# Weight dequantisation moved from VectorE pieces to a DRAM preset plus accumulating DMAs during attention

A Trainium2 kernel in raw Bass, reviewed for correctness before it was run.

## The reference

~~~python
import numpy as np
import jax
import jax.numpy as jnp
def _softmax(x, axis=-1):
    return jax.nn.softmax(x, axis=axis)
def _gelu(x):
    return jax.nn.gelu(x, approximate=True)
def _silu(x):
    return jax.nn.silu(x)
def _sigmoid(x):
    return jax.nn.sigmoid(x)
def _layernorm(x, axis=-1, eps=1e-05):
    m = jnp.mean(x, axis=axis, keepdims=True)
    v = jnp.var(x, axis=axis, keepdims=True)
    return (x - m) / jnp.sqrt(v + eps)
def _scatter_add(tgt, idx, src, axis=0):
    return tgt.at[idx].add(src)
def _segment_sum(src, seg, n):
    return jax.ops.segment_sum(src, seg, n)
kernel_name = 'mk_prb_d1_jaxref_r4_3f738c'
def setup_inputs(seed: int=0):
    np.random.seed(seed)
    _w = jnp.asarray
    def _L0_attn_setup():
        import jax, jax.numpy as jnp
        import numpy as np
        HIDDEN = 1024
        N_HEADS = 32
        N_KV_HEADS = 8
        HEAD_DIM = HIDDEN // N_HEADS
        N_REP = N_HEADS // N_KV_HEADS
        KV_DIM = N_KV_HEADS * HEAD_DIM
        def _kaiming_uniform(key, out_f, in_f):
            bound = 1.0 / np.sqrt(in_f)
            return jax.random.uniform(key, (out_f, in_f), jnp.float32, -bound, bound)
        def bitnet_linear(x, weight, scale_param):
            s = jnp.maximum(jnp.mean(jnp.abs(weight), axis=1), 1e-08)
            binary_w = jnp.sign(weight / s[:, None])
            y = jnp.einsum('bsi,oi->bso', x, binary_w)
            y = y * (s * scale_param)[None, None, :]
            return jnp.nan_to_num(y, nan=0.0, posinf=1000000.0, neginf=-1000000.0)
        key = jax.random.key(seed)
        ks = jax.random.split(key, 5)
        return {'hidden_states': jax.random.normal(ks[0], (1, 512, HIDDEN), jnp.float32), 'q_weight': _kaiming_uniform(ks[1], HIDDEN, HIDDEN), 'q_scale': jnp.ones((HIDDEN,), jnp.float32), 'k_weight': _kaiming_uniform(ks[2], KV_DIM, HIDDEN), 'k_scale': jnp.ones((KV_DIM,), jnp.float32), 'v_weight': _kaiming_uniform(ks[3], KV_DIM, HIDDEN), 'v_scale': jnp.ones((KV_DIM,), jnp.float32), 'o_weight': _kaiming_uniform(ks[4], HIDDEN, HIDDEN), 'o_scale': jnp.ones((HIDDEN,), jnp.float32)}
    _L0_attn_in = _L0_attn_setup()
    def _L0_ffn_setup():
        import jax, jax.numpy as jnp
        import numpy as np
        GROUP_SIZE = 128
        def dequantize(imatrix, scales, zeros, group_size, out_dtype):
            rs = jnp.repeat(scales, group_size, axis=0)
            rz = jnp.repeat(zeros, group_size, axis=0)
            return ((imatrix.astype(rs.dtype) - rz.astype(rs.dtype)) * rs).astype(out_dtype)
        key = jax.random.key(seed)
        ks = jax.random.split(key, 10)
        H, I, G = (1024, 3584, GROUP_SIZE)
        B, S = (4, 512)
        x = jax.random.normal(ks[0], (B, S, H), dtype=jnp.float32)
        gate_w = jax.random.randint(ks[1], (H, I), 0, 16, dtype=jnp.int32)
        gate_z = jax.random.randint(ks[2], (H // G, I), 0, 16, dtype=jnp.int32)
        gate_s = jax.random.uniform(ks[3], (H // G, I), dtype=jnp.float32) * 0.01
        up_w = jax.random.randint(ks[4], (H, I), 0, 16, dtype=jnp.int32)
        up_z = jax.random.randint(ks[5], (H // G, I), 0, 16, dtype=jnp.int32)
        up_s = jax.random.uniform(ks[6], (H // G, I), dtype=jnp.float32) * 0.01
        down_w = jax.random.randint(ks[7], (I, H), 0, 16, dtype=jnp.int32)
        down_z = jax.random.randint(ks[8], (I // G, H), 0, 16, dtype=jnp.int32)
        down_s = jax.random.uniform(ks[9], (I // G, H), dtype=jnp.float32) * 0.01
        return {'x': x, 'gate_w': gate_w, 'gate_z': gate_z, 'gate_s': gate_s, 'up_w': up_w, 'up_z': up_z, 'up_s': up_s, 'down_w': down_w, 'down_z': down_z, 'down_s': down_s}
    _L0_ffn_in = _L0_ffn_setup()
    _d = {'L0_attn_hidden_states': _L0_attn_in['hidden_states'], 'L0_attn_q_weight': _L0_attn_in['q_weight'], 'L0_attn_q_scale': _L0_attn_in['q_scale'], 'L0_attn_k_weight': _L0_attn_in['k_weight'], 'L0_attn_k_scale': _L0_attn_in['k_scale'], 'L0_attn_v_weight': _L0_attn_in['v_weight'], 'L0_attn_v_scale': _L0_attn_in['v_scale'], 'L0_attn_o_weight': _L0_attn_in['o_weight'], 'L0_attn_o_scale': _L0_attn_in['o_scale'], 'L0_ffn_gate_w': _L0_ffn_in['gate_w'], 'L0_ffn_gate_z': _L0_ffn_in['gate_z'], 'L0_ffn_gate_s': _L0_ffn_in['gate_s'], 'L0_ffn_up_w': _L0_ffn_in['up_w'], 'L0_ffn_up_z': _L0_ffn_in['up_z'], 'L0_ffn_up_s': _L0_ffn_in['up_s'], 'L0_ffn_down_w': _L0_ffn_in['down_w'], 'L0_ffn_down_z': _L0_ffn_in['down_z'], 'L0_ffn_down_s': _L0_ffn_in['down_s']}
    _x0 = _d['L0_attn_hidden_states']
    _d['L0_attn_hidden_states'] = jax.random.normal(jax.random.fold_in(jax.random.key(seed), 1), (2, 1024, 1024), dtype=_x0.dtype)
    del _x0
    return _d
def reference(L0_attn_hidden_states, L0_attn_q_weight, L0_attn_q_scale, L0_attn_k_weight, L0_attn_k_scale, L0_attn_v_weight, L0_attn_v_scale, L0_attn_o_weight, L0_attn_o_scale, L0_ffn_gate_w, L0_ffn_gate_z, L0_ffn_gate_s, L0_ffn_up_w, L0_ffn_up_z, L0_ffn_up_s, L0_ffn_down_w, L0_ffn_down_z, L0_ffn_down_s):
    def _L0_attn_ref(hidden_states, q_weight, q_scale, k_weight, k_scale, v_weight, v_scale, o_weight, o_scale):
        import jax, jax.numpy as jnp
        import numpy as np
        HIDDEN = 1024
        N_HEADS = 32
        N_KV_HEADS = 8
        HEAD_DIM = HIDDEN // N_HEADS
        N_REP = N_HEADS // N_KV_HEADS
        KV_DIM = N_KV_HEADS * HEAD_DIM
        def _kaiming_uniform(key, out_f, in_f):
            bound = 1.0 / np.sqrt(in_f)
            return jax.random.uniform(key, (out_f, in_f), jnp.float32, -bound, bound)
        def bitnet_linear(x, weight, scale_param):
            s = jnp.maximum(jnp.mean(jnp.abs(weight), axis=1), 1e-08)
            binary_w = jnp.sign(weight / s[:, None])
            y = jnp.einsum('bsi,oi->bso', x, binary_w)
            y = y * (s * scale_param)[None, None, :]
            return jnp.nan_to_num(y, nan=0.0, posinf=1000000.0, neginf=-1000000.0)
        b, s, _ = hidden_states.shape
        q = bitnet_linear(hidden_states, q_weight, q_scale)
        k = bitnet_linear(hidden_states, k_weight, k_scale)
        v = bitnet_linear(hidden_states, v_weight, v_scale)
        q = q.reshape(b, s, N_HEADS, HEAD_DIM).transpose(0, 2, 1, 3)
        k = k.reshape(b, s, N_KV_HEADS, HEAD_DIM).transpose(0, 2, 1, 3)
        v = v.reshape(b, s, N_KV_HEADS, HEAD_DIM).transpose(0, 2, 1, 3)
        k = jnp.repeat(k, N_REP, axis=1)
        v = jnp.repeat(v, N_REP, axis=1)
        scores = jnp.einsum('bhqd,bhkd->bhqk', q, k) / np.sqrt(HEAD_DIM)
        attn = jax.nn.softmax(scores, axis=-1)
        out = jnp.einsum('bhqk,bhkd->bhqd', attn, v)
        out = out.transpose(0, 2, 1, 3).reshape(b, s, HIDDEN)
        return bitnet_linear(out, o_weight, o_scale)
    def _L0_ffn_ref(x, gate_w, gate_z, gate_s, up_w, up_z, up_s, down_w, down_z, down_s):
        import jax, jax.numpy as jnp
        import numpy as np
        GROUP_SIZE = 128
        def dequantize(imatrix, scales, zeros, group_size, out_dtype):
            rs = jnp.repeat(scales, group_size, axis=0)
            rz = jnp.repeat(zeros, group_size, axis=0)
            return ((imatrix.astype(rs.dtype) - rz.astype(rs.dtype)) * rs).astype(out_dtype)
        dt = x.dtype
        gate_proj = dequantize(gate_w, gate_s, gate_z, GROUP_SIZE, dt)
        up_proj = dequantize(up_w, up_s, up_z, GROUP_SIZE, dt)
        down_proj = dequantize(down_w, down_s, down_z, GROUP_SIZE, dt)
        gate = jax.nn.silu(jnp.dot(x, gate_proj))
        up = jnp.dot(x, up_proj)
        return jnp.dot(gate * up, down_proj)
    x = L0_attn_hidden_states
    xn = _layernorm(x, axis=-1)
    x = x + _L0_attn_ref(xn, L0_attn_q_weight, L0_attn_q_scale, L0_attn_k_weight, L0_attn_k_scale, L0_attn_v_weight, L0_attn_v_scale, L0_attn_o_weight, L0_attn_o_scale) + _L0_ffn_ref(xn, L0_ffn_gate_w, L0_ffn_gate_z, L0_ffn_gate_s, L0_ffn_up_w, L0_ffn_up_z, L0_ffn_up_s, L0_ffn_down_w, L0_ffn_down_z, L0_ffn_down_s)
    return x
_drawn_inputs = setup_inputs
def setup_inputs(seed=0):
    import zlib
    import numpy as np
    out = dict(_drawn_inputs(seed))
    spreads = {'L0_attn_q_scale': (1.0, 0.6),
     'L0_attn_k_scale': (1.0, 0.6),
     'L0_attn_v_scale': (1.0, 0.6),
     'L0_attn_o_scale': (1.0, 0.6)}
    factors = {'L0_attn_q_weight': 8.0,
     'L0_attn_k_weight': 8.0,
     'L0_attn_v_weight': 8.0,
     'L0_attn_o_weight': 8.0}
    for name, (base, spread) in spreads.items():
        noise = np.random.default_rng([zlib.crc32(name.encode()), seed]).standard_normal(out[name].shape)
        drawn = base * np.exp(spread * noise) if base else spread * noise
        out[name] = jnp.asarray(drawn.astype(out[name].dtype))
    for name, factor in factors.items():
        out[name] = (out[name] * factor).astype(out[name].dtype)
    return out
~~~

## The kernel before

This version passed the check below.

Parts that the change does not touch are left out, as marked.

~~~python
import concourse.bass as bass
from concourse import mybir
from contextlib import ExitStack
P = 128
T, H = 2048, 1024
S = 1024
KT = H // P
I = 3584
IT = I // P
PAIRS = IT // 2
D = 32
FQ, FK = 8, 2
NC = T // 512
NX = T // P
EPS = 1e-5
FMAX = 3.4028234663852886e38
XS = 256.0
QB = 4096.0
MU = 16384.0
UNITS, STEPS = 32, 512
LEAD = 25
PIECES = 6 * IT
HALVES = 2
RING = 4
FLOOR = 2.0 ** -60
RMAX = bass.bass_isa.ReduceOp.max
def round_of(u, kt):
    return 8 * u + kt
def duo_of(u, j, hp):
    return 8 * u + 2 * j + hp
GU_VISITS = 8 * IT
DN_VISITS = 2 * 2 * IT
HALF_VISITS = GU_VISITS + DN_VISITS
TURNS = (1, 2)
# ... lines 35 to 38 left out
DN_BLOCKS = 2 * (IT // 4)
HALF_BLOCKS = IT + DN_BLOCKS
# ... lines 41 to 62 left out
def layer_kernel(nc, x, wq, sq, wk, sk, wv, sv, wo, so, gw, gz, gs, uw, uz, us, dw, dz, ds, out, zscr, wscr, yscr, kscr, vscr, rscr):
    f32, f16, i32 = mybir.dt.float32, mybir.dt.float16, mybir.dt.int32
    ALU = mybir.AluOpType
    ACT = mybir.ActivationFunctionType
    AX = mybir.AxisListType.X
    add, sub, mult, amin, amax, iseq = ALU.add, ALU.subtract, ALU.mult, ALU.min, ALU.max, ALU.is_equal
    ctx = ExitStack()
    with ctx:
        def sb(name, shape, dt=f32):
            return ctx.enter_context(nc.sbuf_tensor(name, shape, dt))
        def sem(name):
            return ctx.enter_context(nc.semaphore(name))
# ... lines 75 to 77 left out
        zone_b = zone[:, 64 * 256:139 * 256]
        def view(zone, kb, words, dt=f32):
            v = zone[:, kb * 256:kb * 256 + words]
            return v if dt == f32 else v.bitcast(dt)
        xs = view(zone_a, 0, 16384).rearrange("p (n c) -> p n c", n=NX)
        znat = view(zone_b, 12, 3072, i32)[0:IT, :]
        zf16 = view(zone_b, 24, 1536, f16)[0:IT, :]
        bn = view(zone_b, 30, NX * 12).rearrange("p (n c) -> p n c", n=NX)
        wT = view(zone_b, 32, 6144, f16).rearrange("p (k c) -> p k c", k=KT)
# ... lines 87 to 92 left out
        rv2 = view(zone_b, 64, 1024).rearrange("p (n c) -> p n c", n=2)
        fin = view(zone_b, 68, 512, i32)
        qz = view(zone_a, 0, 16384, f16).rearrange("p (g h c) -> p g h c", g=16, h=2)
        vz = view(zone_b, 0, 4096).rearrange("p (g k d) -> p g k d", g=16, k=8)
        kz = view(zone_b, 16, 4096, f16).rearrange("p (n h c) -> p n h c", n=4, h=2)
        prob = view(zone_b, 0, 8192).rearrange("p (n c) -> p n c", n=8)
        qst = view(zone_b, 32, 3072, f16).rearrange("p (n h c) -> p n h c", n=3, h=4)
        kst = view(zone_b, 44, 1024, f16).rearrange("p (n c) -> p n c", n=2)
        vst = view(zone_b, 48, 512).rearrange("p (n k d) -> p n k d", n=2, k=8)
        num = view(zone_b, 56, 1024).rearrange("p (n c) -> p n c", n=2)
        den = view(zone_b, 60, 1024).rearrange("p (n c) -> p n c", n=2)
        duo = [view(zone_b, kb, 1024) for kb in (52, 64, 68)]
        wst = [view(zone_b, kb, 512, i32) for kb in (50, 72)]
        zone_d = zone_b[:, 74 * 256:75 * 256]
        mxs = zone_d[:, 0:64].rearrange("p (n h c) -> p n h c", n=2, h=2)
        mhl = zone_d[:, 64:80].bitcast(f16)
        ones = zone_d[:, 80:112]
        dcp = zone_d[:, 112:144].rearrange("p (n c) -> p n c", n=2)
        woT = view(zone_b, 32, 4096, f16).rearrange("p (k c) -> p k c", k=KT)
        woraw = view(zone_b, 48, 2048).rearrange("p (n c) -> p n c", n=2)
        wosg = view(zone_b, 64, 1024, f16).rearrange("p (n c) -> p n c", n=2)
        yo2 = view(zone_b, 64, 1024).rearrange("p (n c) -> p n c", n=2)
        fino = view(zone_b, 68, 1024, i32).rearrange("p (n c) -> p n c", n=2)
        ro = view(zone_b, 0, 2048).rearrange("p (n c) -> p n c", n=4)
        snat_g = view(zone_b, 0, 1024)[0:IT, :].rearrange("t (g c) -> t g c", g=KT)
# ... lines 118 to 132 left out
        zone_c = sb("zone_c", [P, 736])
        zst = zone_c[:, 0:512].bitcast(f16).rearrange("p (n c) -> p n c", n=2)
        mrow = zone_c[:, 512:640].bitcast(f16).rearrange("p (n c) -> p n c", n=2)
        tab = zone_c[:, 0:IT * 16].rearrange("p (t m g) -> p t m g", t=IT, m=2)
# ... lines 137 to 149 left out
        dinv = view(zone_b, 14, 224).rearrange("p (t o) -> p t o", t=IT)
        few = view(zone_b, 15, 448, i32)
        flo = view(zone_b, 17, 64)
        own = view(zone_b, 18, 64)
        ps = ctx.enter_context(nc.psum_tensor("ps", [P, 8, 512], f32))
        def bank16(b):
            return ps[:, b, :].bitcast(f16)
        names = """x_in0 x_in1 x_in2 x_in3 w_in0 w_in1 par_in snat_in znat_in z_out ident sgn_done abs_done wT_pe wT_out
            stat_ok std_ok norm_ok xc_ok xp_ok h_ok l_ok xh_pe xl_pe xh_out xl_out snat_pe z_ok pmx_ok pmr_ok
            cm_ok cmr_ok fac_ok chain
            qkv_pe y_ok r_ok h2_ok lq_ok vr_ok v_pe v_out
            kv_out q_in0 q_in1 q_in2 m_in0 m_in1 m_in2 k_in0 k_in1 v_in0 v_in1 const_ok
            s_pe max_ok mhl_ok m_pe mrow_ok st_pe exp_ok pv_pe dn_pe sum_ok ev_ok evd_ok
            dc_in0 dc_in1 rc_ok rs_out rb_in0 rb_in1 mu_ok oh_ok ol_ok
            piece_in0 piece_in1 sub_ok wz_out0 wz_out1 wgu_in0 wgu_in1 wd_in evb_ok
            wo_in0 wo_in1 wosgn_ok woabs_ok woT_pe woT_out co_ok o_pe yo_ok ro_ok acc_ok
            y_out0 y_out1 y_out2 y_out3 wr_in0 wr_in1 wr_in2 wr_in3
            first_pe second_pe act_ok dve_ok hi_ok lo_ok add_ok y_in0 y_in1 y_in2 y_in3 xr_in0 xr_in1 turn_pe turn_ok out_ok""".split()
        s = {n: sem(n) for n in names}
        WSRC = [(wq, i * P) for i in range(FQ)] + [(wk, i * P) for i in range(FK)] + [(wv, i * P) for i in range(FK)]
        NW = len(WSRC)
        QKV = [10, 11] + list(range(10))
        block = ctx.enter_context(nc.Block())
        @block.sync
        def _(sp):
            w_sem = [s["w_in0"], s["w_in1"]]
            def load_x(bt):
# ... lines 177 to 179 left out
            def load_w(k):
                if k >= 2:
                    sp.wait_ge(s["sgn_done"], k - 1)
                    sp.wait_ge(s["abs_done"], k - 1)
                src, w0 = WSRC[k]
                sp.dma_start(wraw[:, k % 2, :], src[w0:w0 + P, :]).then_inc(w_sem[k % 2], 16)
            load_x(0)
            load_w(0)
# ... lines 188 to 195 left out
            for m, zsrc in enumerate((gz, uz)):
                sp.dma_start(znat[:, m * 1024:(m + 1) * 1024].rearrange("t (g c) -> t g c", g=KT),
                             zsrc.rearrange("g (t c) -> t g c", c=P)).then_inc(s["znat_in"], 16)
            sp.dma_start(znat[:, 2048:3072], dz).then_inc(s["znat_in"], 16)
            for k in range(6, 9):
                load_w(k)
            load_x(3)
            for k in range(9, NW):
                load_w(k)
            sp.wait_ge(s["z_ok"], 1)
            sp.dma_start(zscr.rearrange("t m c -> t (m c)"), zf16).then_inc(s["z_out"], 16)
            def load_q(u):
                g, c0, buf = u // 2, 512 * (u % 2), u % 3
# ... lines 209 to 237 left out
            def spread_inverse(u):
                sp.wait_ge(s["rs_out"], 16 * (u + 1))
                for h in range(4):
                    sp.dma_start(den[32 * h:32 * h + 32, u % 2, :], rscr[u, 512 * h:512 * h + 512].partition_broadcast(32)
                                 ).then_inc(s[f"rb_in{u % 2}"], 16)
            sp.wait_ge(s["lq_ok"], 20 + 1)
# ... lines 244 to 247 left out
            sp.wait_ge(s["kv_out"], 32)
            load_k(0)
            load_q(0)
            load_q(1)
            load_v(0)
            load_q(2)
            load_k(1)
            sp.wait_ge(s["lq_ok"], 40 + 1)
            sp.wait_ge(s["h2_ok"], 40)
            sp.wait_ge(s["v_out"], 8)
            store_kv(1)
            load_m(0)
            def load_piece(p):
                t, m, j = p // 6, p % 6 // 2, p % 2
                if m < 2:
                    src = (gw, uw)[m].rearrange("(g p) i -> p g i", p=P)[:, 4 * j:4 * j + 4, t * P:(t + 1) * P]
                    dst = wst[j].rearrange("p (g c) -> p g c", g=4)
                else:
                    src, dst = dw[t * P:(t + 1) * P, j * 512:(j + 1) * 512], wst[j]
                sp.dma_start(dst, src).then_inc(s[f"piece_in{j}"], 16)
                sp.dma_start(zst[:, j, :], zscr[t, m, j * 512:(j + 1) * 512].partition_broadcast(P)
                             ).then_inc(s[f"piece_in{j}"], 16)
            def store_piece(p):
                t, m, j = p // 6, p % 6 // 2, p % 2
                sp.dma_start(wscr[t, m, :, j * 512:(j + 1) * 512], zst[:, j, :]).then_inc(s[f"wz_out{j}"], 16)
            sp.wait_ge(s["z_out"], 16)
            load_piece(0)
            load_piece(1)
            for e in range(STEPS):
                u, k = e // 16, e % 16
                if e % 3 == 0 and e // 3 < PIECES:
                    sp.wait_ge(s["sub_ok"], e // 3 + 1)
                    store_piece(e // 3)
                if e % 3 == 2 and e // 3 + 2 < PIECES:
                    sp.wait_ge(s[f"wz_out{e // 3 % 2}"], 16 * (e // 6 + 1))
                    load_piece(e // 3 + 2)
                if u % 2 == 0 and k == 2 and u + 2 < UNITS:
                    if u:
                        sp.wait_ge(s["pv_pe"], round_of(u, 0))
                    load_v(u // 2 + 1)
                if k == 7 and u:
                    compact_sums(u - 1)
                if k == 8 and u + 1 < UNITS:
                    load_m(u + 1)
                if k == 13 and u:
                    store_inverse(u - 1)
                if k == 15 and u:
                    spread_inverse(u - 1)
                if k == 14 and u + 3 < UNITS:
                    sp.wait_ge(s["st_pe"], 16 * u + 16)
                    load_q(u + 3)
                    if u % 2 == 1:
                        if u == 11:
                            sp.wait_ge(s["kv_out"], 64)
                        load_k(u // 2 + 2)
            compact_sums(UNITS - 1)
            sp.wait_ge(s["pv_pe"], 8 * UNITS)
            sp.wait_ge(s["dn_pe"], 4 * UNITS)
            sp.wait_ge(s["sub_ok"], PIECES)
            sp.dma_start(snat_g, gs.rearrange("g (t c) -> t g c", c=P)).then_inc(s["snat_in"], 16)
            sp.dma_start(snat_u, us.rearrange("g (t c) -> t g c", c=P)).then_inc(s["snat_in"], 16)
            sp.dma_start(snat_d, ds).then_inc(s["snat_in"], 16)
            wo_sem = [s["wo_in0"], s["wo_in1"]]
            for i in range(FQ):
                if i == 2:
                    store_inverse(UNITS - 1)
                    spread_inverse(UNITS - 1)
                if i >= 2:
                    sp.wait_ge(s["wosgn_ok"], i - 1)
                    sp.wait_ge(s["woabs_ok"], i - 1)
                sp.dma_start(woraw[:, i % 2, :], wo[i * P:(i + 1) * P, :]).then_inc(wo_sem[i % 2], 16)
            def load_block(k):
                hf, j, buf = k // HALF_BLOCKS, k % HALF_BLOCKS, k % RING
                if j < IT:
                    src = wscr[j, 0:2, :, :].rearrange("m p c -> p m c")
                    dst = ring[:, buf, :].rearrange("p (m c) -> p m c", m=2)
                else:
                    oh, q = (j - IT) // (IT // 4), (j - IT) % (IT // 4)
                    src = wscr[4 * q:4 * q + 4, 2, :, 512 * oh:512 * oh + 512].rearrange("t p c -> p t c")
                    dst = ring[:, buf, :].rearrange("p (t c) -> p t c", t=4)
                if k >= RING:
                    sp.wait_ge(s["second_pe"], block_visit(k - RING) + 1)
                sp.dma_start(dst, src).then_inc(s[f"wr_in{buf}"], 16)
            def store_y(ot, m0, b):
                for s2 in range(2):
# ... lines 333 to 335 left out
                                 ro[:, 2 * b + s2, :]).then_inc(s[f"y_out{2 * b + s2}"], 16)
            def load_sums(hf, oh):
                src = yscr[4 * oh:4 * oh + 4, :, hf * S:(hf + 1) * S].rearrange("o p c -> p o c")
                sp.dma_start(sums(hf, oh), src).then_inc(s[f"y_in{2 * hf + oh}"], 16)
            def rows_of(of, hf, n):
                oh, th = n // 2, n % 2
                return of[hf, 512 * th:512 * th + 512, 512 * oh:512 * oh + 512].rearrange("(b p) c -> p b c", p=P)
            def load_rows(hf, n):
                sp.dma_start(rows(hf, n), rows_of(x, hf, n)).then_inc(s[f"xr_in{n % 2}"], 16)
            def store_rows(hf, n):
                sp.wait_ge(s["turn_ok"], 4 * (4 * hf + n) + 4)
                sp.dma_start(rows_of(out, hf, n), rows(hf, n)).then_inc(s["out_ok"], 16)
            for j in range(2):
                sp.wait_ge(s[f"wz_out{j}"], 16 * (PIECES // 2))
            sp.wait_ge(s["woT_pe"], FQ)
            sp.wait_ge(s["woabs_ok"], FQ)
            load_block(0)
            load_block(1)
            for b in range(2):
                if b == 1:
                    sp.wait_ge(s["ol_ok"], UNITS)
                    load_block(2)
                    load_block(3)
                with sp.Fori(0, FQ) as ot:
                    store_y(ot, ot * 2 + 16 * b, b)
            for j in range(4):
# ... lines 362 to 391 left out
            sp.wait_ge(s["out_ok"], 16 * 8)
        @block.gpsimd
        def _(pool):
            nc.gpsimd.memset(id32[:], 0.0).then_inc(s["ident"], 1)
            nc.gpsimd.memset(id16[:], 0.0).then_inc(s["ident"], 1)
            pool.wait_ge(s["ident"], 2)
            for m in (id32, id16):
                nc.gpsimd.affine_select(out=m[:], in_=m[:], compare_op=ALU.not_equal, fill=1.0, base=0,
                                        pattern=[[-1, P]], channel_multiplier=1).then_inc(s["ident"], 1)
            for bt in range(4):
                for j in range(2):
                    i = 4 * bt + 2 + j
                    pool.wait_ge(s["norm_ok"], 4 * bt + j + 1)
                    nc.gpsimd.tensor_scalar(xs[:, i, :], xs[:, i, :], 64.0, -64.0, amin, amax).then_inc(s["xp_ok"], 1)
            pool.wait_ge(s["cm_ok"], 1)
            nc.gpsimd.partition_all_reduce(cmr, cm, P, RMAX).then_inc(s["cmr_ok"], 1)
            pool.wait_ge(s["qkv_pe"], 12 * NC)
            pool.wait_ge(s["lq_ok"], 10 * NC + 1)
            nc.gpsimd.memset(kst[96:98, :, :], MU).then_inc(s["const_ok"], 1)
            pool.wait_ge(s["const_ok"], 1)
            nc.gpsimd.memset(ones, 1.0).then_inc(s["const_ok"], 1)
            def add_pair(u, j, hp):
                n, e = duo_of(u, j, hp), 16 * u + 4 * j + hp
                pool.wait_ge(s["exp_ok"], e + 3)
                if n >= 3:
                    pool.wait_ge(s["dn_pe"], (n - 3) // 2 + 1)
                nc.gpsimd.tensor_tensor(duo[n % 3], prob[:, e % 8, :], prob[:, (e + 2) % 8, :], add).then_inc(s["sum_ok"], 1)
            def divide(u):
                pool.wait_ge(s[f"rb_in{u % 2}"], 64 * (u // 2 + 1))
                nc.gpsimd.tensor_tensor(num[:, u % 2, :], num[:, u % 2, :], den[:, u % 2, :], mult).then_inc(s["mu_ok"], 1)
            def tail_of(u):
                pool.wait_ge(s["oh_ok"], u + 1)
                c0 = 512 * (u % 2)
                nc.gpsimd.tensor_tensor(qz[:, u // 2, 1, c0:c0 + 512], num[:, u % 2, :], qz[:, u // 2, 0, c0:c0 + 512], sub
                                        ).then_inc(s["ol_ok"], 1)
            for u in range(UNITS):
                if u >= 2:
                    divide(u - 2)
                for j in range(4):
                    for hp in range(2):
                        add_pair(u, j, hp)
                    if u >= 2 and j == 2:
                        tail_of(u - 2)
            for u in range(UNITS - 2, UNITS):
                divide(u)
                tail_of(u)
            pool.wait_ge(s["pmx_ok"], 1)
            nc.gpsimd.partition_all_reduce(pmr, pmx, P, RMAX).then_inc(s["pmr_ok"], 1)
            pool.wait_ge(s["pmx_ok"], 2)
            nc.gpsimd.partition_all_reduce(pmr2, pmx2, P, RMAX).then_inc(s["pmr_ok"], 1)
            for j in range(4):
                pool.wait_ge(s[f"y_out{j}"], 16 * FQ + 16)
            def split_hidden(hf, t):
                n = IT * hf + t
                pool.wait_ge(s["dve_ok"], gu_visit(hf, t, KT - 1) + 1)
                nc.gpsimd.tensor_copy(hT[:, t, 0, :], sil[:, t % 2, :]).then_inc(s["hi_ok"], 1)
                pool.wait_ge(s["hi_ok"], n + 1)
                nc.gpsimd.tensor_tensor(hT[:, t, 1, :], sil[:, t % 2, :], hT[:, t, 0, :], sub).then_inc(s["lo_ok"], 1)
            def add_attention(hf, oh, s2):
                pool.wait_ge(s["act_ok"], dn_visit(hf, oh, IT - 1, s2) + 1)
                pool.wait_ge(s[f"y_in{2 * hf + oh}"], 16)
                to = sums(hf, oh)[:, 2 * s2, :]
                nc.gpsimd.tensor_tensor(to, to, sil[:, s2, :], add).then_inc(s["add_ok"], 1)
            for hf in range(HALVES):
                for t in range(IT):
                    if hf == 1 and t == 24:
                        pool.wait_ge(s["out_ok"], 16 * 4)
                    split_hidden(hf, t)
                for oh in range(2):
# ... lines 461 to 463 left out
        def _(act):
            A = nc.scalar.activation
# ... lines 466 to 484 left out
            for bt in range(4):
                if bt + 1 < 4:
                    signs(bt + 1)
                for i in range(4 * bt, 4 * bt + 4):
                    if i % 4 == 2 and bt + 1 < 4:
                        deviation(bt + 1)
                    act.wait_ge(s["xc_ok" if i % 4 < 2 else "xp_ok"], 2 * bt + i % 2 + 1)
                    if i >= 2:
                        act.wait_ge(s["xh_pe"], i - 1)
# ... lines 494 to 511 left out
            def head(c, b2, s2, p):
# ... lines 513 to 519 left out
                act.nop(nofuse=True)
                A(dst, src, ACT.Copy, scale=fac[:, k:k + 1]).then_inc(s["h2_ok"], 1)
            with act.Fori(0, 2) as b2:
                act_qkv(b2, 0)
                act_qkv(b2, 1)
            def exp_step(e):
                act.wait_ge(s["st_pe"], e + 1)
                if e >= 8:
                    u, kt = (e - 8) // 16, (e - 8) % 16 // 2
                    act.wait_ge(s["pv_pe"], round_of(u, kt) + 1)
                    act.wait_ge(s["sum_ok"], duo_of(u, kt // 2, e % 2) + 1)
                A(prob[:, e % 8, :].rearrange("p (a c) -> p a c", a=2), ps[:, 2 + 2 * (e % 2):4 + 2 * (e % 2), :],
                  ACT.Exp, scale=gam[:, 0:1]).then_inc(s["exp_ok"], 1)
# ... lines 533 to 618 left out
        def _(dve):
            V = nc.vector
# ... lines 621 to 623 left out
            w_sem = [s["w_in0"], s["w_in1"]]
            def weights(bt):
                for k in range(3 * bt, 3 * bt + 3):
                    dve.wait_ge(w_sem[k % 2], 16 * (k // 2 + 1))
                    V.tensor_reduce(ssum[:, k:k + 1], wraw[:, k % 2, :], AX, add,
                                    apply_absolute_value=True).then_inc(s["abs_done"], 1)
                    dve.wait_ge(s["wT_pe"], k + 1)
                    V.tensor_copy(wT[:, :, k * P:(k + 1) * P],
                                  bank16(k % 2).rearrange("p (k c) -> p k c", k=KT)).then_inc(s["wT_out"], 1)
            def statistics(bt):
# ... lines 634 to 641 left out
                b4 = slice(4 * bt, 4 * bt + 4)
                V.tensor_scalar(ve, mv[:, b4, 1], EPS, None, add).then_inc(s["stat_ok"], 1)
                ch.inc(V.tensor_scalar(fl[:, b4], mv[:, b4, 1], 0.0, 0.0, mult, iseq))
                ch.inc(V.tensor_scalar(mark[:, b4], mv[:, b4, 0], 0.0, None, mult))
                settle()
                ch.inc(V.tensor_scalar(fl[:, b4], fl[:, b4], XS, None, mult))
            def normalise(bt):
                dve.wait_ge(s["std_ok"], bt + 1)
# ... lines 650 to 656 left out
                settle()
                ch.inc(V.tensor_scalar(t4, t4, -0.5, 1.5, mult, add))
                settle()
                ch.inc(V.tensor_tensor(rs, rs, t4, mult))
                settle()
                for j in (2, 3, 0, 1):
                    i = 4 * bt + j
                    V.tensor_scalar(xs[:, i, :], xs[:, i, :], mv[:, i, 0:1], rs[:, j:j + 1], sub, mult
                                    ).then_inc(s["norm_ok"], 1)
                for j in range(2):
# ... lines 667 to 669 left out
            def row_tails(tiles):
                for i in tiles:
# ... lines 672 to 674 left out
                    V.scalar_tensor_tensor(lst[:, i % 2, :], xs[:, i, :], fl[:, i:i + 1], hst[:, i % 2, :],
                                           mult, sub).then_inc(s["l_ok"], 1)
            weights(0)
            statistics(0)
            normalise(0)
            for bt in range(4):
                if bt + 1 < 4:
                    weights(bt + 1)
                    statistics(bt + 1)
                row_tails(range(4 * bt, 4 * bt + 2))
                if bt + 1 < 4:
                    normalise(bt + 1)
                row_tails(range(4 * bt + 2, 4 * bt + 4))
            dve.wait_ge(s["znat_in"], 48)
            V.tensor_copy(zf16, znat).then_inc(s["z_ok"], 1)
            dve.wait_ge(s["par_in"], 64)
            dve.wait_ge(s["abs_done"], NW)
            def channel_scales(a, b):
                ch.inc(V.tensor_scalar(cc[:, a:b], ssum[:, a:b], 1.0 / H, 1e-8, mult, amax))
                settle()
                ch.inc(V.tensor_tensor(cc[:, a:b], cc[:, a:b], spar[:, a:b], mult))
                settle()
                ch.inc(V.tensor_scalar(cc[:, a:b], cc[:, a:b], FMAX, -FMAX, amin, amax))
                settle()
            channel_scales(0, 12)
            ch.inc(V.tensor_scalar(cc[:, 0:12], cc[:, 0:12], 1.0 / XS, None, mult))
            settle()
            for j, (a, b) in enumerate(((0, 8), (8, 10), (10, 12))):
                ins = V.tensor_reduce(cm[:, j:j + 1], cc[:, a:b], AX, amax, apply_absolute_value=True)
                if j < 2:
                    ch.inc(ins)
                else:
                    ins.then_inc(s["cm_ok"], 1)
            dve.wait_ge(s["cmr_ok"], 1)
            ch.inc(V.tensor_scalar(cmr, cmr, 1e-30, None, amax))
            settle()
            ch.inc(V.reciprocal(fac, cmr))
            ch.inc(V.tensor_tensor(gam, cmr[:, 0:1], cmr[:, 1:2], mult))
            settle()
            ch.inc(V.tensor_scalar(gam, gam, (256.0 * 1024.0 / QB) ** 2 / float(D) ** 0.5, None, mult))
            V.tensor_scalar(fac, fac, QB / (256.0 * 1024.0), None, mult).then_inc(s["fac_ok"], 1)
            def guard(y, r, f):
                ch.inc(V.tensor_scalar(r, y, 1e6, -1e6, amin, amax))
# ... lines 718 to 724 left out
            def dve_qkv(b2, s2):
                c = 2 * b2 + s2
                for p in range(12):
                    dve.wait_ge(s["y_ok"], 12 * c + p + 7)
                    dve.wait_ge(s["r_ok"], 12 * c + p + 2)
                    if p >= 2:
                        dve.wait_ge(s["lq_ok"], 10 * c + max(p - 3, 0) + 1)
                    dst = rv2[:, p, :] if p < 2 else r2[:, p % 2, :]
                    guard(y2[:, p % 2, :], dst, fin).then_inc(s["r_ok"], 1)
                    if p < 2:
                        dve.wait_ge(s["r_ok"], 12 * c + p + 3)
                        V.tensor_scalar(dst, dst, fac[:, 2:3], None, mult).then_inc(s["vr_ok"], 1)
                    if p >= 3:
                        tail(c, b2, s2, p - 1)
                    if p == 7:
                        for fv in range(2):
                            dve.wait_ge(s["v_pe"], 2 * c + fv + 1)
                            src = ps[:, 6 + fv, :].rearrange("p (t g d) -> p g t d", t=4, g=4)
                            to = vz[:, bass.ds(b2 * 8 + fv * 4, 4), 4 * s2:4 * s2 + 4, :]
                            dve.nop(nofuse=True)
                            V.tensor_copy(to, src).then_inc(s["v_out"], 1)
                tail(c, b2, s2, 11)
            def tail(c, b2, s2, p):
                f = QKV[p]
                dve.wait_ge(s["h2_ok"], 10 * c + p - 1)
                k = 0 if f < 8 else 1
                z, f0 = (qz, b2 * 8 + f) if f < 8 else (kz, b2 * 2 + (f - 8))
                hd = z[:, bass.ds(f0, 1), 0, s2 * 512:(s2 + 1) * 512].rearrange("p a c -> p (a c)")
                to = z[:, bass.ds(f0, 1), 1, s2 * 512:(s2 + 1) * 512].rearrange("p a c -> p (a c)")
                V.scalar_tensor_tensor(to, r2[:, p % 2, :], fac[:, k:k + 1], hd, mult, sub).then_inc(s["lq_ok"], 1)
            with dve.Fori(0, 2) as b2:
                ch.enter(ch0, b2, 48)
# ... lines 757 to 766 left out
                    V.tensor_reduce(mxs[:, u % 2, half, i % 16:i % 16 + 1], ps[:, half, :], AX, amax).then_inc(s["max_ok"], 1)
            def split_max(u):
                dve.wait_ge(s["max_ok"], 32 * u + 32)
                m = mxs[:, u % 2, 0, :]
                ch.inc(V.tensor_tensor(m, m, mxs[:, u % 2, 1, :], amax))
                settle()
                ch.inc(V.tensor_scalar(mhl[:, 0:16], m, -1.0 / MU, None, mult))
                settle()
                V.scalar_tensor_tensor(mhl[:, 16:32], m, -1.0 / MU, mhl[:, 0:16], mult, sub).then_inc(s["mhl_ok"], 1)
            def copy_rows(u):
                dve.wait_ge(s["m_pe"], u + 1)
                V.tensor_copy(mrow[0:32, u % 2, :], ps[0:32, 7, 0:64].bitcast(f16)).then_inc(s["mrow_ok"], 1)
            def dequantise(p):
                dve.wait_ge(s[f"piece_in{p % 2}"], 32 * (p // 2 + 1))
                V.tensor_tensor(zst[:, p % 2, :], wst[p % 2], zst[:, p % 2, :], sub).then_inc(s["sub_ok"], 1)
            def invert(u):
                dve.wait_ge(s[f"dc_in{u % 2}"], 64 * (u // 2 + 1))
                V.reciprocal(dcp[:, u % 2, :], dcp[:, u % 2, :]).then_inc(s["rc_ok"], 1)
            for i in range(LEAD):
                row_max(i)
                if i == 15:
                    split_max(0)
                if i == 17:
                    copy_rows(0)
            for e in range(STEPS):
                u, k = e // 16, e % 16
                if e + LEAD < STEPS:
                    row_max(e + LEAD)
                if k == 6 and u + 1 < UNITS:
                    split_max(u + 1)
                if k == 7 and u + 1 < UNITS:
                    copy_rows(u + 1)
                if k == 12 and u:
                    invert(u - 1)
                if e % 3 == 0 and e // 3 < PIECES:
                    dequantise(e // 3)
            wo_sem = [s["wo_in0"], s["wo_in1"]]
            def output_magnitude(i):
                dve.wait_ge(wo_sem[i % 2], 16 * (i // 2 + 1))
                V.tensor_reduce(ssum[:, 12 + i:13 + i], woraw[:, i % 2, :], AX, add,
                                apply_absolute_value=True).then_inc(s["woabs_ok"], 1)
            invert(UNITS - 1)
            for i in range(2):
                output_magnitude(i)
            for i in range(FQ):
                if i >= 2:
                    output_magnitude(i)
                dve.wait_ge(s["woT_pe"], i + 1)
                V.tensor_copy(woT[:, :, i * P:(i + 1) * P],
                              bank16(2 + i % 2).rearrange("p (k c) -> p k c", k=KT)).then_inc(s["woT_out"], 1)
            dve.wait_ge(s["woabs_ok"], FQ)
            channel_scales(12, 20)
            ch.inc(V.tensor_scalar(fac[:, 2:3], cmr[:, 2:3], 256.0 * 1024.0 / QB, None, mult))
            settle()
            V.tensor_scalar(cc[:, 12:20], cc[:, 12:20], fac[:, 2:3], None, mult).then_inc(s["co_ok"], 1)
            dve.wait_ge(s["snat_pe"], 1)
            for j in range(2):
                dve.wait_ge(s[f"wz_out{j}"], 16 * (PIECES // 2))
            ch.inc(V.tensor_scalar(tab.rearrange("p t m g -> p m g t"),
                                   ps[:, 6, 0:448].rearrange("p (m g t) -> p m g t", m=2, g=KT), 1.0 / XS, None, mult))
            ch.inc(V.tensor_copy(dtab.rearrange("p t o -> p o t"), ps[:, 7, 0:224].rearrange("p (o t) -> p o t", o=FQ)))
            settle()
            ch.inc(V.tensor_reduce(cmx, tab, AX, amax, apply_absolute_value=True))
            settle()
            V.tensor_copy(pmx, cmx[:, :, 0]).then_inc(s["pmx_ok"], 1)
            V.tensor_copy(pmx2, cmx[:, :, 1]).then_inc(s["pmx_ok"], 1)
            def limited(table, sizes, wide, mask):
                ch.inc(V.scalar_tensor_tensor(sizes, table, -1.0, table, mult, amax))
                settle()
                ch.inc(V.tensor_tensor(mask, sizes, wide, ALU.is_lt))
# ... lines 837 to 843 left out
            ch.inc(V.tensor_scalar(floor, most, FLOOR, 1e-36, mult, amax))
            ch.inc(V.tensor_scalar(kept, most, 0.0, None, ALU.not_equal))
            settle()
            limited(flat, inv.rearrange("p t m g -> p (t m) g"), floor.unsqueeze(2).broadcast_to([P, 56, KT]), few2)
# ... lines 848 to 858 left out
            ch.inc(V.scalar_tensor_tensor(tab[:, :, 1, KT - 1], pmx, 2.0 ** -12, tab[:, :, 1, KT - 1], mult, mult))
            ch.inc(V.tensor_scalar(pmr, pmr, 2.0 ** 12, None, mult))
            settle()
            ch.inc(V.tensor_tensor(dtab, dtab, pmr.unsqueeze(2).broadcast_to([P, IT, FQ]), mult))
# ... lines 863 to 867 left out
            ch.inc(V.tensor_scalar(dfl, dmx, FLOOR, 1e-36, mult, amax))
            ch.inc(V.tensor_scalar(dkept, dmx, 0.0, None, ALU.not_equal))
            settle()
            limited(dtab, dinv, dfl.unsqueeze(1).broadcast_to([P, IT, FQ]), few[:, 0:224].rearrange("p (t o) -> p t o", t=IT))
# ... lines 872 to 892 left out
            def dve_up(hf, t, g):
# ... lines 894 to 896 left out
                if g < KT - 1:
                    V.tensor_scalar(pair, pair, tab[:, t, 1, g:g + 1], None, mult).then_inc(s["dve_ok"], 1)
                else:
                    dve.wait_ge(s["act_ok"], v + 1)
                    h = sil[:, s2, :].rearrange("p (a c) -> p a c", a=2)
                    V.scalar_tensor_tensor(h, pair, tab[:, t, 1, g:g + 1], h, mult, mult).then_inc(s["dve_ok"], 1)
            def dve_down(hf, oh, it, s2):
# ... lines 904 to 906 left out
                if it < IT - 1:
                    V.tensor_scalar(pair, pair, dtab[:, it, o:o + 1], None, mult).then_inc(s["dve_ok"], 1)
                else:
                    dve.wait_ge(s[f"y_in{2 * hf + oh}"], 16)
                    to = sums(hf, oh)[:, 2 * s2 + 1, :].rearrange("p (a c) -> p a c", a=2)
                    V.scalar_tensor_tensor(to, pair, dtab[:, it, o:o + 1], to, mult, add).then_inc(s["dve_ok"], 1)
            def dve_turn(hf, n, s2):
                m, th = 4 * hf + n, n % 2
                dve.wait_ge(s[f"xr_in{n % 2}"], 16 * (n // 2 + 1) if hf == 0 else 16 * 4)
                for b in range(4):
                    i = 8 * hf + 4 * th + b
                    dve.wait_ge(s["turn_pe"], 4 * m + b + 1)
                    V.scalar_tensor_tensor(rows(hf, n)[:, b, :], ps[:, 4 * s2 + b, :], mark[:, i:i + 1], rows(hf, n)[:, b, :],
                                           add, add).then_inc(s["turn_ok"], 1)
            for hf in range(HALVES):
                for j in range(PAIRS):
# ... lines 923 to 935 left out
        def _(pe):
            MM = nc.tensor.matmul
            TR = nc.tensor.transpose
# ... lines 939 to 1154 left out
_INS = ['L0_attn_hidden_states', 'L0_attn_q_weight', 'L0_attn_q_scale', 'L0_attn_k_weight', 'L0_attn_k_scale',
# ... lines 1156 to 1158 left out
def kernel(**inputs):
# ... lines 1160 to 1165 left out
    for name in _INS:
        a = _np.ascontiguousarray(inputs[name])
        arrays[f"in_{name}_dram"] = a
        args.append(nc.dram_tensor(f"in_{name}_dram", a.shape, _mybir.dt.from_np(a.dtype), kind="ExternalInput").ap())
    args.append(nc.dram_tensor("out_0_dram", (2, 1024, 1024), _mybir.dt.float32, kind="ExternalOutput").ap())
    args.append(nc.dram_tensor("zero_points", (28, 3, 1024), _mybir.dt.float16, kind="Internal").ap())
    args.append(nc.dram_tensor("dequantised", (28, 3, 128, 1024), _mybir.dt.float16, kind="Internal").ap())
    args_kv = [nc.dram_tensor("keys", (4, 2, 128, 1024), _mybir.dt.float16, kind="Internal").ap(),
               nc.dram_tensor("values", (16, 128, 256), _mybir.dt.float32, kind="Internal").ap(),
               nc.dram_tensor("inverse_sums", (32, 2048), _mybir.dt.float32, kind="Internal").ap()]
    args.append(nc.dram_tensor("attention", (8, 128, 2048), _mybir.dt.float32, kind="Internal").ap())
# ... lines 1177 to 1180 left out
~~~

## The change

The change takes the subtraction of zero points out of VectorE and out of SBUF. The zero points are negated once when they are cast to fp16. A SyncE DMA then broadcasts each tile's negated row into `wscr`, and a GpSimd DMA with `accum_op=add` adds the int32 weights on top, casting on the way. The 84 tiles are spread over the attention steps, so the FFN weights are ready in DRAM when the block loads begin, without staging buffers or 168 vector instructions.

~~~diff
--- before.py
+++ after.py
@@ -18,9 +18,9 @@
 QB = 4096.0
 MU = 16384.0
 UNITS, STEPS = 32, 512
 LEAD = 25
-PIECES = 6 * IT
+TILES = 3 * IT
 HALVES = 2
 RING = 4
 FLOOR = 2.0 ** -60
 RMAX = bass.bass_isa.ReduceOp.max
@@ -101,9 +101,9 @@
         vst = view(zone_b, 48, 512).rearrange("p (n k d) -> p n k d", n=2, k=8)
         num = view(zone_b, 56, 1024).rearrange("p (n c) -> p n c", n=2)
         den = view(zone_b, 60, 1024).rearrange("p (n c) -> p n c", n=2)
         duo = [view(zone_b, kb, 1024) for kb in (52, 64, 68)]
-        wst = [view(zone_b, kb, 512, i32) for kb in (50, 72)]
+        wst = view(zone_b, 72, 512, i32)
         zone_d = zone_b[:, 74 * 256:75 * 256]
         mxs = zone_d[:, 0:64].rearrange("p (n h c) -> p n h c", n=2, h=2)
         mhl = zone_d[:, 64:80].bitcast(f16)
         ones = zone_d[:, 80:112]
@@ -160,9 +160,9 @@
             qkv_pe y_ok r_ok h2_ok lq_ok vr_ok v_pe v_out
             kv_out q_in0 q_in1 q_in2 m_in0 m_in1 m_in2 k_in0 k_in1 v_in0 v_in1 const_ok
             s_pe max_ok mhl_ok m_pe mrow_ok st_pe exp_ok pv_pe dn_pe sum_ok ev_ok evd_ok
             dc_in0 dc_in1 rc_ok rs_out rb_in0 rb_in1 mu_ok oh_ok ol_ok
-            piece_in0 piece_in1 sub_ok wz_out0 wz_out1 wgu_in0 wgu_in1 wd_in evb_ok
+            preset weights wgu_in0 wgu_in1 wd_in evb_ok
             wo_in0 wo_in1 wosgn_ok woabs_ok woT_pe woT_out co_ok o_pe yo_ok ro_ok acc_ok
             y_out0 y_out1 y_out2 y_out3 wr_in0 wr_in1 wr_in2 wr_in3
             first_pe second_pe act_ok dve_ok hi_ok lo_ok add_ok y_in0 y_in1 y_in2 y_in3 xr_in0 xr_in1 turn_pe turn_ok out_ok""".split()
         s = {n: sem(n) for n in names}
@@ -256,32 +256,16 @@
             sp.wait_ge(s["h2_ok"], 40)
             sp.wait_ge(s["v_out"], 8)
             store_kv(1)
             load_m(0)
-            def load_piece(p):
-                t, m, j = p // 6, p % 6 // 2, p % 2
-                if m < 2:
-                    src = (gw, uw)[m].rearrange("(g p) i -> p g i", p=P)[:, 4 * j:4 * j + 4, t * P:(t + 1) * P]
-                    dst = wst[j].rearrange("p (g c) -> p g c", g=4)
-                else:
-                    src, dst = dw[t * P:(t + 1) * P, j * 512:(j + 1) * 512], wst[j]
-                sp.dma_start(dst, src).then_inc(s[f"piece_in{j}"], 16)
-                sp.dma_start(zst[:, j, :], zscr[t, m, j * 512:(j + 1) * 512].partition_broadcast(P)
-                             ).then_inc(s[f"piece_in{j}"], 16)
-            def store_piece(p):
-                t, m, j = p // 6, p % 6 // 2, p % 2
-                sp.dma_start(wscr[t, m, :, j * 512:(j + 1) * 512], zst[:, j, :]).then_inc(s[f"wz_out{j}"], 16)
+            def preset_weights(n):
+                t, m = n // 3, n % 3
+                sp.dma_start(wscr[t, m, :, :], zscr[t, m, :].partition_broadcast(P)).then_inc(s["preset"], 16)
             sp.wait_ge(s["z_out"], 16)
-            load_piece(0)
-            load_piece(1)
             for e in range(STEPS):
                 u, k = e // 16, e % 16
-                if e % 3 == 0 and e // 3 < PIECES:
-                    sp.wait_ge(s["sub_ok"], e // 3 + 1)
-                    store_piece(e // 3)
-                if e % 3 == 2 and e // 3 + 2 < PIECES:
-                    sp.wait_ge(s[f"wz_out{e // 3 % 2}"], 16 * (e // 6 + 1))
-                    load_piece(e // 3 + 2)
+                if e % 6 == 0 and e // 6 < TILES:
+                    preset_weights(e // 6)
                 if u % 2 == 0 and k == 2 and u + 2 < UNITS:
                     if u:
                         sp.wait_ge(s["pv_pe"], round_of(u, 0))
                     load_v(u // 2 + 1)
@@ -302,9 +286,8 @@
                         load_k(u // 2 + 2)
             compact_sums(UNITS - 1)
             sp.wait_ge(s["pv_pe"], 8 * UNITS)
             sp.wait_ge(s["dn_pe"], 4 * UNITS)
-            sp.wait_ge(s["sub_ok"], PIECES)
             sp.dma_start(snat_g, gs.rearrange("g (t c) -> t g c", c=P)).then_inc(s["snat_in"], 16)
             sp.dma_start(snat_u, us.rearrange("g (t c) -> t g c", c=P)).then_inc(s["snat_in"], 16)
             sp.dma_start(snat_d, ds).then_inc(s["snat_in"], 16)
             wo_sem = [s["wo_in0"], s["wo_in1"]]
@@ -344,10 +327,9 @@
                 sp.dma_start(rows(hf, n), rows_of(x, hf, n)).then_inc(s[f"xr_in{n % 2}"], 16)
             def store_rows(hf, n):
                 sp.wait_ge(s["turn_ok"], 4 * (4 * hf + n) + 4)
                 sp.dma_start(rows_of(out, hf, n), rows(hf, n)).then_inc(s["out_ok"], 16)
-            for j in range(2):
-                sp.wait_ge(s[f"wz_out{j}"], 16 * (PIECES // 2))
+            sp.wait_ge(s["weights"], 16 * TILES)
             sp.wait_ge(s["woT_pe"], FQ)
             sp.wait_ge(s["woabs_ok"], FQ)
             load_block(0)
             load_block(1)
@@ -423,14 +405,26 @@
                 pool.wait_ge(s["oh_ok"], u + 1)
                 c0 = 512 * (u % 2)
                 nc.gpsimd.tensor_tensor(qz[:, u // 2, 1, c0:c0 + 512], num[:, u % 2, :], qz[:, u // 2, 0, c0:c0 + 512], sub
                                         ).then_inc(s["ol_ok"], 1)
+            def add_weights(n):
+                t, m = n // 3, n % 3
+                pool.wait_ge(s["preset"], 16 * (n + 1))
+                if m < 2:
+                    src = (gw, uw)[m].rearrange("(g p) i -> p g i", p=P)[:, :, t * P:(t + 1) * P]
+                    dst = wscr[t, m, :, :].rearrange("p (g c) -> p g c", g=KT)
+                else:
+                    src, dst = dw[t * P:(t + 1) * P, :], wscr[t, m, :, :]
+                nc.gpsimd.dma_start(dst, src, accum_op=add, max_dma_last_dim=4096).then_inc(s["weights"], 16)
             for u in range(UNITS):
                 if u >= 2:
                     divide(u - 2)
                 for j in range(4):
                     for hp in range(2):
                         add_pair(u, j, hp)
+                        n = duo_of(u, j, hp)
+                        if n % 3 == 2 and n // 3 < TILES:
+                            add_weights(n // 3)
                     if u >= 2 and j == 2:
                         tail_of(u - 2)
             for u in range(UNITS - 2, UNITS):
                 divide(u)
@@ -685,9 +679,9 @@
                 if bt + 1 < 4:
                     normalise(bt + 1)
                 row_tails(range(4 * bt + 2, 4 * bt + 4))
             dve.wait_ge(s["znat_in"], 48)
-            V.tensor_copy(zf16, znat).then_inc(s["z_ok"], 1)
+            V.tensor_scalar(zf16, znat, -1.0, None, mult).then_inc(s["z_ok"], 1)
             dve.wait_ge(s["par_in"], 64)
             dve.wait_ge(s["abs_done"], NW)
             def channel_scales(a, b):
                 ch.inc(V.tensor_scalar(cc[:, a:b], ssum[:, a:b], 1.0 / H, 1e-8, mult, amax))
@@ -775,11 +769,8 @@
                 V.scalar_tensor_tensor(mhl[:, 16:32], m, -1.0 / MU, mhl[:, 0:16], mult, sub).then_inc(s["mhl_ok"], 1)
             def copy_rows(u):
                 dve.wait_ge(s["m_pe"], u + 1)
                 V.tensor_copy(mrow[0:32, u % 2, :], ps[0:32, 7, 0:64].bitcast(f16)).then_inc(s["mrow_ok"], 1)
-            def dequantise(p):
-                dve.wait_ge(s[f"piece_in{p % 2}"], 32 * (p // 2 + 1))
-                V.tensor_tensor(zst[:, p % 2, :], wst[p % 2], zst[:, p % 2, :], sub).then_inc(s["sub_ok"], 1)
             def invert(u):
                 dve.wait_ge(s[f"dc_in{u % 2}"], 64 * (u // 2 + 1))
                 V.reciprocal(dcp[:, u % 2, :], dcp[:, u % 2, :]).then_inc(s["rc_ok"], 1)
             for i in range(LEAD):
@@ -797,10 +788,8 @@
                 if k == 7 and u + 1 < UNITS:
                     copy_rows(u + 1)
                 if k == 12 and u:
                     invert(u - 1)
-                if e % 3 == 0 and e // 3 < PIECES:
-                    dequantise(e // 3)
             wo_sem = [s["wo_in0"], s["wo_in1"]]
             def output_magnitude(i):
                 dve.wait_ge(wo_sem[i % 2], 16 * (i // 2 + 1))
                 V.tensor_reduce(ssum[:, 12 + i:13 + i], woraw[:, i % 2, :], AX, add,
@@ -819,10 +808,8 @@
             ch.inc(V.tensor_scalar(fac[:, 2:3], cmr[:, 2:3], 256.0 * 1024.0 / QB, None, mult))
             settle()
             V.tensor_scalar(cc[:, 12:20], cc[:, 12:20], fac[:, 2:3], None, mult).then_inc(s["co_ok"], 1)
             dve.wait_ge(s["snat_pe"], 1)
-            for j in range(2):
-                dve.wait_ge(s[f"wz_out{j}"], 16 * (PIECES // 2))
             ch.inc(V.tensor_scalar(tab.rearrange("p t m g -> p m g t"),
                                    ps[:, 6, 0:448].rearrange("p (m g t) -> p m g t", m=2, g=KT), 1.0 / XS, None, mult))
             ch.inc(V.tensor_copy(dtab.rearrange("p t o -> p o t"), ps[:, 7, 0:224].rearrange("p (o t) -> p o t", o=FQ)))
             settle()
~~~

## The check

The check is the build for the chip, then a run in the instruction-level simulator with its race detector on. The run must end, and the outputs must be finite and agree with the reference within bounds. The ways it can end:

A. it passes
B. a data race: two accesses to the same memory (SBUF, PSUM or DRAM) that nothing orders, a PSUM bank conflict among them
C. a semaphore race: a wait that different increments can meet, or an increment or clear that is not ordered with a wait and can change what the wait sees
D. deadlock or hang: instructions wait on each other for ever, whether the build finds the cycle, the simulator stops, or the run times out
E. NaN or inf turns up in an output or on the way
F. wrong values: finite, but they differ from the reference by more than the check allows
G. a read of memory that was never written or still holds another tile's data, or an access out of bounds
H. the build refuses the kernel: no space, an operand or instruction that the hardware rules do not allow, or a check of the builder such as low-precision accumulation
I. the chip stops the program with an error

## The review, before the run

**Layout and values.** `zscr[t, m, g*128+c]` holds the zero point of group g and column t*128+c. The source `"(g p) i -> p g i"` sliced to `t*P:(t+1)*P` is [p, g, c], and the destination is `wscr[t, m]` viewed the same way. For m = 2, `dw[t*P:(t+1)*P, :]` meets `dz[t]`. Both match the old pieces. `V.tensor_scalar(zf16, znat, -1.0, None, mult)` gives integers from -15 to 0, and the sums lie in -15..15, exact in fp16. A -0.0 does no harm.

**Counts.** Presets run at `e % 6 == 0` with `e // 6 < TILES`, so n = 0..83, the last at e = 498. Accumulates run at duo 3n+2, the last at duo 251 of 256. `weights` therefore reaches 16*84 = 1344, exactly what SyncE waits for before `load_block(0)`. That wait asks for the full total, so the order in which the accumulates finish does not matter.

**Deadlock.** GpSimd needs preset n at duo 3n+2; SyncE issues it at e = 6n. The tight SyncE wait is `st_pe >= 16u+16` at k = 14. Through the eight-deep `prob` ring it needs about duo 8u+3, hence presets with 6n <= 16u, which SyncE has already issued. `compact_sums(u-1)` at k = 7 needs duos up to 8u-1, hence presets up to e = 16u-6. No cycle found.

**Removed waits.** `sub_ok` and `wz_out` protected `wst` and `zst`. Nothing shown writes either any more, so `tab` over `zst` needs no wait. `woraw` at 48-56 KiB overlaps `vst` and `duo[0]`, covered by the `pv_pe` and `dn_pe` waits. `snat_g` over `prob` is covered by the same two.

**DRAM ordering of `zscr` and `wscr`.** Presets read `zscr` after `z_out >= 16`: safe. Block loads follow the `weights` total: safe. Preset n to accumulate n rests only on `pool.wait_ge(s["preset"], 16 * (n + 1))`. An accumulate reads its destination and writes it back, so it must not start before that preset has landed.

**The `preset` semaphore.** This deserves the least trust. All 84 presets increment one semaphore, and SyncE waits on none of them before issuing the next. Preset 0 goes out at e = 0 and preset 1 at e = 6. Between them only the u = 0 `load_v(1)` is issued, with its `pv_pe` wait skipped by `if u:`. In unit 3 the presets at k = 0 and k = 6 also have no wait between them in the loop.

Two 256 KiB DRAM-to-DRAM copies can thus be in flight together. GpSimd waits for 16, and preset 1 can supply some or all of that count while preset 0 is unfinished. The Trainium skill's DMA page says completion is not FIFO per issuing engine and asks for one semaphore per in-flight slot, not one per stream. Issuing both from SyncE does not close the gap.

The rest of the kernel avoids this. It uses `q_in0..2`, `wr_in0..3` and `dc_in0/1`, and `rs_out` is waited on before the next store. `dve_turn` even waits for the full `16 * 4` on `xr_in` in the second half instead of an intermediate count. The removed piece loads alternated two semaphores and reloaded only after the slot's store. Nothing equivalent exists for `preset`. A detector that asks whether different increments can meet a wait should object at the first tile, even if the simulated timing yields correct values. The same gap could be reported as a DRAM race on `wscr`.

**Build rules.** The DMA page ties accumulation and casting each to the GpSimd path, which this uses. It does not state that int32 into fp16 with an add in one DMA is accepted. `max_dma_last_dim=4096` is also unconfirmed against the 2048-element accumulate limit that page gives. This is the second doubt.

**Uninitialised data.** Every `wscr` tile is fully preset before it is accumulated into, provided the wait means what it intends.

Chances: A 0.17, B 0.09, C 0.57, D 0.02, E 0.01, F 0.03, G 0.01, H 0.09, I 0.01.

Forecast: C

## The result

The version failed with a semaphore race.

~~~text
SemaphoreRace: Pool (I-1505) waits for semaphore $175 preset >= 16, which can be met by SP (I-168) (incremented it to 16) and also by SP (I-170) (incremented it to 32): on hardware the wait may pass after either.
~~~

## The repair

A later version passed the same check. Against the failing version:

~~~diff
--- before.py
+++ after.py
@@ -155,19 +155,19 @@
         def bank16(b):
             return ps[:, b, :].bitcast(f16)
         names = """x_in0 x_in1 x_in2 x_in3 w_in0 w_in1 par_in snat_in znat_in z_out ident sgn_done abs_done wT_pe wT_out
             stat_ok std_ok norm_ok xc_ok xp_ok h_ok l_ok xh_pe xl_pe xh_out xl_out snat_pe z_ok pmx_ok pmr_ok
             cm_ok cmr_ok fac_ok chain
             qkv_pe y_ok r_ok h2_ok lq_ok vr_ok v_pe v_out
             kv_out q_in0 q_in1 q_in2 m_in0 m_in1 m_in2 k_in0 k_in1 v_in0 v_in1 const_ok
             s_pe max_ok mhl_ok m_pe mrow_ok st_pe exp_ok pv_pe dn_pe sum_ok ev_ok evd_ok
             dc_in0 dc_in1 rc_ok rs_out rb_in0 rb_in1 mu_ok oh_ok ol_ok
-            preset weights wgu_in0 wgu_in1 wd_in evb_ok
+            preset0 preset1 preset2 preset3 weights0 weights1 weights2 weights3 wgu_in0 wgu_in1 wd_in evb_ok
             wo_in0 wo_in1 wosgn_ok woabs_ok woT_pe woT_out co_ok o_pe yo_ok ro_ok acc_ok
             y_out0 y_out1 y_out2 y_out3 wr_in0 wr_in1 wr_in2 wr_in3
             first_pe second_pe act_ok dve_ok hi_ok lo_ok add_ok y_in0 y_in1 y_in2 y_in3 xr_in0 xr_in1 turn_pe turn_ok out_ok""".split()
         s = {n: sem(n) for n in names}
         WSRC = [(wq, i * P) for i in range(FQ)] + [(wk, i * P) for i in range(FK)] + [(wv, i * P) for i in range(FK)]
         NW = len(WSRC)
         QKV = [10, 11] + list(range(10))
         block = ctx.enter_context(nc.Block())
         @block.sync
@@ -253,19 +253,21 @@
             load_q(2)
             load_k(1)
             sp.wait_ge(s["lq_ok"], 40 + 1)
             sp.wait_ge(s["h2_ok"], 40)
             sp.wait_ge(s["v_out"], 8)
             store_kv(1)
             load_m(0)
             def preset_weights(n):
                 t, m = n // 3, n % 3
-                sp.dma_start(wscr[t, m, :, :], zscr[t, m, :].partition_broadcast(P)).then_inc(s["preset"], 16)
+                if n >= 4:
+                    sp.wait_ge(s[f"weights{n % 4}"], 16 * (n // 4))
+                sp.dma_start(wscr[t, m, :, :], zscr[t, m, :].partition_broadcast(P)).then_inc(s[f"preset{n % 4}"], 16)
             sp.wait_ge(s["z_out"], 16)
             for e in range(STEPS):
                 u, k = e // 16, e % 16
                 if e % 6 == 0 and e // 6 < TILES:
                     preset_weights(e // 6)
                 if u % 2 == 0 and k == 2 and u + 2 < UNITS:
                     if u:
                         sp.wait_ge(s["pv_pe"], round_of(u, 0))
                     load_v(u // 2 + 1)
@@ -322,19 +324,20 @@
                 sp.dma_start(sums(hf, oh), src).then_inc(s[f"y_in{2 * hf + oh}"], 16)
             def rows_of(of, hf, n):
                 oh, th = n // 2, n % 2
                 return of[hf, 512 * th:512 * th + 512, 512 * oh:512 * oh + 512].rearrange("(b p) c -> p b c", p=P)
             def load_rows(hf, n):
                 sp.dma_start(rows(hf, n), rows_of(x, hf, n)).then_inc(s[f"xr_in{n % 2}"], 16)
             def store_rows(hf, n):
                 sp.wait_ge(s["turn_ok"], 4 * (4 * hf + n) + 4)
                 sp.dma_start(rows_of(out, hf, n), rows(hf, n)).then_inc(s["out_ok"], 16)
-            sp.wait_ge(s["weights"], 16 * TILES)
+            for j in range(4):
+                sp.wait_ge(s[f"weights{j}"], 16 * (TILES // 4))
             sp.wait_ge(s["woT_pe"], FQ)
             sp.wait_ge(s["woabs_ok"], FQ)
             load_block(0)
             load_block(1)
             for b in range(2):
                 if b == 1:
                     sp.wait_ge(s["ol_ok"], UNITS)
                     load_block(2)
                     load_block(3)
@@ -402,25 +405,25 @@
                 pool.wait_ge(s[f"rb_in{u % 2}"], 64 * (u // 2 + 1))
                 nc.gpsimd.tensor_tensor(num[:, u % 2, :], num[:, u % 2, :], den[:, u % 2, :], mult).then_inc(s["mu_ok"], 1)
             def tail_of(u):
                 pool.wait_ge(s["oh_ok"], u + 1)
                 c0 = 512 * (u % 2)
                 nc.gpsimd.tensor_tensor(qz[:, u // 2, 1, c0:c0 + 512], num[:, u % 2, :], qz[:, u // 2, 0, c0:c0 + 512], sub
                                         ).then_inc(s["ol_ok"], 1)
             def add_weights(n):
                 t, m = n // 3, n % 3
-                pool.wait_ge(s["preset"], 16 * (n + 1))
+                pool.wait_ge(s[f"preset{n % 4}"], 16 * (n // 4 + 1))
                 if m < 2:
                     src = (gw, uw)[m].rearrange("(g p) i -> p g i", p=P)[:, :, t * P:(t + 1) * P]
                     dst = wscr[t, m, :, :].rearrange("p (g c) -> p g c", g=KT)
                 else:
                     src, dst = dw[t * P:(t + 1) * P, :], wscr[t, m, :, :]
-                nc.gpsimd.dma_start(dst, src, accum_op=add, max_dma_last_dim=4096).then_inc(s["weights"], 16)
+                nc.gpsimd.dma_start(dst, src, accum_op=add, max_dma_last_dim=4096).then_inc(s[f"weights{n % 4}"], 16)
             for u in range(UNITS):
                 if u >= 2:
                     divide(u - 2)
                 for j in range(4):
                     for hp in range(2):
                         add_pair(u, j, hp)
                         n = duo_of(u, j, hp)
                         if n % 3 == 2 and n // 3 < TILES:
                             add_weights(n // 3)
~~~

## Why

**The fault.** SyncE issues `preset_weights(n)` at each `e % 6 == 0` while `e // 6 < TILES`. Each call ends in `.then_inc(s["preset"], 16)` and no call waits for an earlier one. GpSimd guards each accumulate with `pool.wait_ge(s["preset"], 16 * (n + 1))`. That threshold means "preset n has landed" only if preset n+1 cannot have added to the count while preset n is unfinished, and no line ensures that.

**How the message arises.** Only n = 0 gives the threshold 16, so I-1505 is the wait of `add_weights(0)`, which GpSimd reaches after the pair with `duo_of(0, 1, 0)` = 2. The increments to 16 and to 32 are the first two on `preset`. In SyncE's order those are the presets at e = 0 and e = 6.

Between them the loop holds only `load_v(u // 2 + 1)` at k = 2 of unit 0, where `if u:` skips the `pv_pe` wait. The other loop branches that run in unit 0 come at k = 8 and k = 14. Preset 1 can therefore be issued while preset 0 is unfinished, and its increments can fill the count of 16. The tool says just this: the wait "can be met by" both instructions.

The same arithmetic applies at later tiles wherever two presets are in flight. The message names the first.

**What the repair does.** Two parts together remove the fault.

- The increment goes to `preset{n % 4}` and the wait becomes `16 * (n // 4 + 1)`. Neighbouring presets no longer share a semaphore.
- For `n >= 4`, `preset_weights` first runs `sp.wait_ge(s[f"weights{n % 4}"], 16 * (n // 4))`. Preset n is issued only after accumulate n-4 has landed. That accumulate was issued after GpSimd's wait for preset n-4. So no semaphore gains its next 16 before the wait for the previous 16 has passed.

With four semaphores but no reuse wait, preset n and preset n+4 would share one, and only SyncE's other waits in the loop (such as `st_pe` at k = 14 and `compact_sums` at k = 7) could keep them apart; that variant was not run.

The split of `weights` into four is needed because SyncE now waits on intermediate counts. Accumulate n waits for preset n, which waits for accumulate n-4, so two accumulates on one `weights{j}` never overlap. A single `weights` with thresholds such as 16, 32 and so on would probably bring the same race there (not run).

The final loop waits for `16 * (TILES // 4)` = 336 on each of four semaphores, 1344 in all. It follows from the split and cures nothing by itself. The old `16 * TILES` asked for every increment there was, so no subset could meet it.

The repair is a real cure, not a way around the detector. Each passed wait now proves that its own DMA has landed, and SyncE may run at most four tiles ahead of the accumulates.

The negated cast, the removed VectorE work and the accumulating cast DMA are unchanged in the repaired version, which passed. They were not at fault.

**What is not settled.** The message concerns the semaphore, not the bytes. Whether the failing version would have computed right values in the simulator, or on a given chip run, is not shown.

## On a chip

Yes, it could do harm: the accumulate might read a `wscr` tile before its preset has fully landed, and the late preset writes could then wipe out the added weights or themselves be lost, giving wrong FFN values without an error. This rests on the Trainium skill's page "DMA: Bandwidth & Descriptors", which reports stale reads on trn2 when two in-flight DMAs share a semaphore, and lost writes when an accumulate meets another write to the same bytes. No chip run of this kernel is shown, so how often it would happen is unknown.

## The review in hindsight

The review forecast C and named the semaphore, the wait and the first tile. What decided it was walking SyncE's loop from e = 0 to e = 6 and asking what orders preset 1 after preset 0. It found only `load_v(1)`, whose `pv_pe` wait is skipped in unit 0. Comparing this with the kernel's numbered semaphores (`q_in0..2`, `wr_in0..3`) supported the step.

It also rightly separated the `weights` wait, which asks for the whole total, from the `preset` wait, which asks for intermediate values. Its second doubt, whether the build accepts an int32-to-fp16 accumulate with `max_dma_last_dim=4096`, was fairly left open. The repaired version keeps that DMA and passed. There is no real flaw to name.

## What to carry to other kernels

When a stream of DMAs shares one semaphore, ask of every intermediate wait whether a later DMA of the stream can be issued before that wait has passed. Issue order from one engine does not help, because completions are not FIFO. Give each in-flight slot its own semaphore, and make the issuer wait for the slot's consumer before using it again. A wait for the full total of all increments cannot be met by a subset of them; a wait for a prefix can be, unless something holds the later DMAs back until that wait has passed or until the DMAs it counts have landed.
